# Semaphore naming in the relational and edge-network layers: table eviction, edge-attribute slot reuse and per-layer DVE chaining

A Trainium2 kernel in raw Bass, reviewed for correctness before it was run.

## The reference

~~~python
import numpy as np
import jax
import jax.numpy as jnp
def _softmax(x, axis=-1):
    return jax.nn.softmax(x, axis=axis)
def _gelu(x):
    return jax.nn.gelu(x, approximate=True)
def _silu(x):
    return jax.nn.silu(x)
def _sigmoid(x):
    return jax.nn.sigmoid(x)
def _layernorm(x, axis=-1, eps=1e-05):
    m = jnp.mean(x, axis=axis, keepdims=True)
    v = jnp.var(x, axis=axis, keepdims=True)
    return (x - m) / jnp.sqrt(v + eps)
def _scatter_add(tgt, idx, src, axis=0):
    return tgt.at[idx].add(src)
def _segment_sum(src, seg, n):
    return jax.ops.segment_sum(src, seg, n)
kernel_name = 'mk_gnn_preln_d4_gnn_r16_60fa2c'
def setup_inputs(seed: int=0):
    np.random.seed(seed)
    _w = jnp.asarray
    def _rec_inputs():
        import jax
        import jax.numpy as jnp
        _gk = jax.random.key(seed)
        x = -0.0007083 + 1.001 * jax.random.normal(jax.random.fold_in(_gk, 1), (6250, 16), jnp.float32)
        _s = jax.random.randint(jax.random.fold_in(_gk, 2), (100000,), 0, 6250, jnp.int32)
        _d = jax.random.randint(jax.random.fold_in(_gk, 3), (100000,), 0, 6250, jnp.int32)
        _loop = jnp.arange(6250, dtype=jnp.int32)
        src = jnp.concatenate([_s, _d, _loop])
        dst = jnp.concatenate([_d, _s, _loop])
        _o = jnp.argsort(dst, stable=True)
        src = src[_o]
        dst = dst[_o]
        edge_attr_16 = -3.57403e-05 + 0.999761 * jax.random.normal(jax.random.fold_in(_gk, 12), (206250, 16), jnp.float32)
        edge_attr_8 = -0.00010739 + 0.99994 * jax.random.normal(jax.random.fold_in(_gk, 13), (206250, 8), jnp.float32)
        edge_type_90 = jax.random.randint(jax.random.fold_in(_gk, 15), (206250,), 0, 90, jnp.int32)
        return (x, src, dst, edge_attr_16, edge_attr_8, edge_type_90)
    x, src, dst, edge_attr_16, edge_attr_8, edge_type_90 = _rec_inputs()
    def _L0_gnn_setup():
        import jax, jax.numpy as jnp
        import numpy as np
        N_NODES = 9375
        N_EDGES = 300000
        def gcn_conv(x, W, b, src, dst, n_nodes):
            h = x @ W
            ones = jnp.ones(dst.shape[0], dtype=h.dtype)
            deg = jax.ops.segment_sum(ones, dst, num_segments=n_nodes)
            dinv = jnp.where(deg > 0, jax.lax.rsqrt(deg), 0.0)
            norm = dinv[src] * dinv[dst]
            msgs = h[src] * norm[:, None]
            out = jax.ops.segment_sum(msgs, dst, num_segments=n_nodes)
            return out + b
        key = jax.random.key(seed)
        k1, k2, k3, k4 = jax.random.split(key, 4)
        x = jax.random.normal(k1, (N_NODES, 16), dtype=jnp.float32)
        edge_index = jax.random.randint(k2, (2, N_EDGES), 0, N_NODES, dtype=jnp.int64)
        W1 = jax.random.normal(k3, (16, 32), dtype=jnp.float32) * (1.0 / np.sqrt(16))
        b1 = jnp.zeros((32,), dtype=jnp.float32)
        W2 = jax.random.normal(k4, (32, 16), dtype=jnp.float32) * (1.0 / np.sqrt(32))
        b2 = jnp.zeros((16,), dtype=jnp.float32)
        return {'x': x, 'edge_index': edge_index, 'W1': W1, 'b1': b1, 'W2': W2, 'b2': b2}
    _L0_gnn_all = _L0_gnn_setup()
    _L0_gnn_in = {k: v for k, v in _L0_gnn_all.items() if k in ('W1', 'b1', 'W2', 'b2')}
    del _L0_gnn_all
    def _L1_gnn_setup():
        import jax, jax.numpy as jnp
        import numpy as np
        N_NODES = 1875
        N_EDGES = 18750
        IN_FEATS = 16
        OUT_FEATS = 16
        EDGE_DIM = 16
        key = jax.random.key(seed)
        ks = jax.random.split(key, 8)
        feat = jax.random.normal(ks[0], (N_NODES, IN_FEATS), dtype=jnp.float32)
        efeat = jax.random.normal(ks[1], (N_EDGES, EDGE_DIM), dtype=jnp.float32)
        W_msg = jax.random.normal(ks[2], (EDGE_DIM, IN_FEATS * OUT_FEATS), dtype=jnp.float32) * 0.1
        b_msg = jnp.zeros((IN_FEATS * OUT_FEATS,), dtype=jnp.float32)
        W_attn = jax.random.normal(ks[3], (EDGE_DIM, IN_FEATS * OUT_FEATS), dtype=jnp.float32) * 0.1
        b_attn = jnp.zeros((IN_FEATS * OUT_FEATS,), dtype=jnp.float32)
        src = jax.random.randint(ks[4], (N_EDGES,), 0, N_NODES, dtype=jnp.int32)
        dst = jax.random.randint(ks[5], (N_EDGES,), 0, N_NODES, dtype=jnp.int32)
        return {'feat': feat, 'efeat': efeat, 'W_msg': W_msg, 'b_msg': b_msg, 'W_attn': W_attn, 'b_attn': b_attn, 'src': src, 'dst': dst}
    _L1_gnn_all = _L1_gnn_setup()
    _L1_gnn_in = {k: v for k, v in _L1_gnn_all.items() if k in ('W_msg', 'b_msg', 'W_attn', 'b_attn')}
    del _L1_gnn_all
    def _L2_gnn_setup():
        import jax, jax.numpy as jnp
        import numpy as np
        N, E, IN, OUT, R, B = (3125, 50000, 16, 16, 90, 30)
        key = jax.random.key(seed)
        ks = jax.random.split(key, 9)
        h = jax.random.normal(ks[0], (N, IN), dtype=jnp.float32)
        he = jax.random.normal(ks[1], (E, IN), dtype=jnp.float32)
        Ws = jax.random.normal(ks[2], (OUT, IN), dtype=jnp.float32) * 0.1
        Wa = jax.random.normal(ks[3], (1, 3 * OUT), dtype=jnp.float32) * 0.1
        weight = jax.random.normal(ks[4], (B, IN, OUT), dtype=jnp.float32) * 0.1
        w_comp = jax.random.normal(ks[5], (R, B), dtype=jnp.float32) * 0.1
        src = jax.random.randint(ks[6], (E,), 0, N)
        dst = jax.random.randint(ks[7], (E,), 0, N)
        rel_type = jax.random.randint(ks[8], (E,), 0, R)
        return {'h': h, 'he': he, 'Ws': Ws, 'Wa': Wa, 'weight': weight, 'w_comp': w_comp, 'src': src, 'dst': dst, 'rel_type': rel_type}
    _L2_gnn_all = _L2_gnn_setup()
    _L2_gnn_in = {k: v for k, v in _L2_gnn_all.items() if k in ('Ws', 'Wa', 'weight', 'w_comp')}
    del _L2_gnn_all
    def _L3_gnn_setup():
        import jax, jax.numpy as jnp
        import numpy as np
        N_NODES = 6250
        N_EDGES = 100000
        IN_DIM = 16
        OUT_DIM = 16
        EDGE_DIM = 8
        key = jax.random.key(seed)
        ks = jax.random.split(key, 7)
        x = jax.random.normal(ks[0], (N_NODES, IN_DIM), dtype=jnp.float32)
        edge_attr = jax.random.normal(ks[1], (N_EDGES, EDGE_DIM), dtype=jnp.float32)
        root_w = jax.random.normal(ks[2], (IN_DIM, OUT_DIM), dtype=jnp.float32) * 0.1
        root_b = jax.random.normal(ks[3], (OUT_DIM,), dtype=jnp.float32) * 0.1
        edge_w = jax.random.normal(ks[4], (EDGE_DIM, OUT_DIM * IN_DIM), dtype=jnp.float32) * 0.1
        edge_b = jax.random.normal(ks[5], (OUT_DIM * IN_DIM,), dtype=jnp.float32) * 0.1
        edge_index = jax.random.randint(ks[6], (2, N_EDGES), 0, N_NODES, dtype=jnp.int64)
        return {'x': x, 'edge_attr': edge_attr, 'root_w': root_w, 'root_b': root_b, 'edge_w': edge_w, 'edge_b': edge_b, 'edge_index': edge_index}
    _L3_gnn_all = _L3_gnn_setup()
    _L3_gnn_in = {k: v for k, v in _L3_gnn_all.items() if k in ('root_w', 'root_b', 'edge_w', 'edge_b')}
    del _L3_gnn_all
    return {'x': x, 'src': src, 'dst': dst, 'edge_attr_16': edge_attr_16, 'edge_attr_8': edge_attr_8, 'edge_type_90': edge_type_90, 'L0_gnn_W1': _L0_gnn_in['W1'], 'L0_gnn_b1': _L0_gnn_in['b1'], 'L0_gnn_W2': _L0_gnn_in['W2'], 'L0_gnn_b2': _L0_gnn_in['b2'], 'L1_gnn_W_msg': _L1_gnn_in['W_msg'], 'L1_gnn_b_msg': _L1_gnn_in['b_msg'], 'L1_gnn_W_attn': _L1_gnn_in['W_attn'], 'L1_gnn_b_attn': _L1_gnn_in['b_attn'], 'L2_gnn_Ws': _L2_gnn_in['Ws'], 'L2_gnn_Wa': _L2_gnn_in['Wa'], 'L2_gnn_weight': _L2_gnn_in['weight'], 'L2_gnn_w_comp': _L2_gnn_in['w_comp'], 'L3_gnn_root_w': _L3_gnn_in['root_w'], 'L3_gnn_root_b': _L3_gnn_in['root_b'], 'L3_gnn_edge_w': _L3_gnn_in['edge_w'], 'L3_gnn_edge_b': _L3_gnn_in['edge_b']}
def reference(x, src, dst, edge_attr_16, edge_attr_8, edge_type_90, L0_gnn_W1, L0_gnn_b1, L0_gnn_W2, L0_gnn_b2, L1_gnn_W_msg, L1_gnn_b_msg, L1_gnn_W_attn, L1_gnn_b_attn, L2_gnn_Ws, L2_gnn_Wa, L2_gnn_weight, L2_gnn_w_comp, L3_gnn_root_w, L3_gnn_root_b, L3_gnn_edge_w, L3_gnn_edge_b):
    import jax
    import jax.numpy as jnp
    def _L0_gnn_ref(x, edge_index, W1, b1, W2, b2):
        import jax, jax.numpy as jnp
        import numpy as np
        N_NODES = 9375
        N_EDGES = 300000
        def gcn_conv(x, W, b, src, dst, n_nodes):
            h = x @ W
            ones = jnp.ones(dst.shape[0], dtype=h.dtype)
            deg = jax.ops.segment_sum(ones, dst, num_segments=n_nodes)
            dinv = jnp.where(deg > 0, jax.lax.rsqrt(deg), 0.0)
            norm = dinv[src] * dinv[dst]
            msgs = h[src] * norm[:, None]
            out = jax.ops.segment_sum(msgs, dst, num_segments=n_nodes)
            return out + b
        n = x.shape[0]
        loops = jnp.arange(n, dtype=edge_index.dtype)
        src = jnp.concatenate([edge_index[0], loops])
        dst = jnp.concatenate([edge_index[1], loops])
        h = jax.nn.relu(gcn_conv(x, W1, b1, src, dst, n))
        out = gcn_conv(h, W2, b2, src, dst, n)
        return out
    def _L1_gnn_ref(feat, efeat, W_msg, b_msg, W_attn, b_attn, src, dst):
        import jax, jax.numpy as jnp
        import numpy as np
        N_NODES = 1875
        N_EDGES = 18750
        IN_FEATS = 16
        OUT_FEATS = 16
        EDGE_DIM = 16
        N, in_f = feat.shape
        E = efeat.shape[0]
        w_m = (efeat @ W_msg + b_msg).reshape(E, in_f, -1)
        w_a = (efeat @ W_attn + b_attn).reshape(E, in_f, -1)
        h_src = feat[src][:, :, None]
        e1 = w_m * h_src
        e2 = w_a * h_src
        seg_max = jax.ops.segment_max(e2, dst, num_segments=N)
        ex = jnp.exp(e2 - seg_max[dst])
        denom = jax.ops.segment_sum(ex, dst, num_segments=N)
        attn = ex / denom[dst]
        ft = jax.ops.segment_sum(e1 * attn, dst, num_segments=N)
        return ft.sum(axis=1)
    def _L2_gnn_ref(h, he, Ws, Wa, weight, w_comp, src, dst, rel_type):
        import jax, jax.numpy as jnp
        import numpy as np
        N, E, IN, OUT, R, B = (3125, 50000, 16, 16, 90, 30)
        n_nodes, in_dim = h.shape
        num_bases, _, out_dim = weight.shape
        num_rels = w_comp.shape[0]
        V = weight.reshape(in_dim, num_bases, out_dim)
        W_rel = jnp.matmul(w_comp, V).reshape(num_rels, in_dim, out_dim)
        h_src = h[src]
        z_src = h_src @ Ws.T
        z_dst = h[dst] @ Ws.T
        z_e = he @ Ws.T
        e = jnp.concatenate([z_src, z_e, z_dst], axis=1) @ Wa.T
        msg = jnp.einsum('ei,eio->eo', h_src, W_rel[rel_type]) * e
        h_out = jax.ops.segment_sum(msg, dst, num_segments=n_nodes)
        return h_out
    def _L3_gnn_ref(x, edge_attr, root_w, root_b, edge_w, edge_b, edge_index):
        import jax, jax.numpy as jnp
        import numpy as np
        N_NODES = 6250
        N_EDGES = 100000
        IN_DIM = 16
        OUT_DIM = 16
        EDGE_DIM = 8
        src = edge_index[0]
        dst = edge_index[1]
        weights = (edge_attr @ edge_w + edge_b).reshape(-1, OUT_DIM, IN_DIM)
        msg = jnp.einsum('eoi,ei->eo', weights, x[src])
        out = x @ root_w + root_b
        out = out.at[dst].add(msg)
        return out
    edge_index = jnp.stack([src, dst])
    h = jnp.maximum(_layernorm(x, axis=-1), 0.0)
    x = x + _L0_gnn_ref(h, edge_index, L0_gnn_W1, L0_gnn_b1, L0_gnn_W2, L0_gnn_b2)
    h = jnp.maximum(_layernorm(x, axis=-1), 0.0)
    x = x + _L1_gnn_ref(h, edge_attr_16, L1_gnn_W_msg, L1_gnn_b_msg, L1_gnn_W_attn, L1_gnn_b_attn, src, dst)
    h = jnp.maximum(_layernorm(x, axis=-1), 0.0)
    x = x + _L2_gnn_ref(h, edge_attr_16, L2_gnn_Ws, L2_gnn_Wa, L2_gnn_weight, L2_gnn_w_comp, src, dst, edge_type_90)
    h = jnp.maximum(_layernorm(x, axis=-1), 0.0)
    x = x + _L3_gnn_ref(h, edge_attr_8, L3_gnn_root_w, L3_gnn_root_b, L3_gnn_edge_w, L3_gnn_edge_b, edge_index)
    return x
_drawn_inputs = setup_inputs
def setup_inputs(seed=0):
    import zlib
    import numpy as np
    out = dict(_drawn_inputs(seed))
    spreads = {'L0_gnn_b1': (0.0, 0.1),
     'L0_gnn_b2': (0.0, 0.1),
     'L1_gnn_b_msg': (0.0, 0.1),
     'L1_gnn_b_attn': (0.0, 0.34)}
    factors = {'L3_gnn_root_b': 4.061}
    for name, (base, spread) in spreads.items():
        noise = np.random.default_rng([zlib.crc32(name.encode()), seed]).standard_normal(out[name].shape)
        drawn = base * np.exp(spread * noise) if base else spread * noise
        out[name] = jnp.asarray(drawn.astype(out[name].dtype))
    for name, factor in factors.items():
        out[name] = (out[name] * factor).astype(out[name].dtype)
    return out
~~~

## The kernel before

This version failed with a data race:

~~~text
RaceCondition: Single-core race (core 0)
READ(arena) without proper synchronization with prior op WRITE(arena) which is DVE instruction #9146, but this READ is only synchronized with DVE instructions through #9145.
Prior Instruction I-8646 : DVE TensorTensor wait:S[n_g0]>=28000 out=[dt.float32@arena_set+15200:[[35600, 125], [1, 50]]] in=[dt.float32@arena_set+16:[[35600, 125], [17, 50]], dt.float32@gate_e_set:[[1650, 125], [1, 50]]] op=AluOpType.add  update:S[rel_dve]++1
Current Instruction I-8648 : DVE TensorTensor wait:S[rel_dve]>=1 out=[dt.float32@arena_set+14400:[[35600, 125], [1, 800]]] in=[dt.float32@arena_set:[[35600, 125], [17, 50], [1, 16]], dt.float32@arena_set+15200:[[35600, 125], [1, 50], [0, 16]]] op=AluOpType.mult  update:S[rel_dve]++1
~~~

Parts that the change does not touch are left out, as marked.

~~~python
import concourse.bass as bass
from concourse import mybir
from contextlib import ExitStack
N, E, F = 6250, 206250, 16
P = 125
C = E // P
J = N // P
R = 90
NB = 30
D8 = 8
BL = 50
NBL = C // BL
HALF = (NBL - 1) // 2
B1 = 10
NB1 = C // B1
HALF1 = (NB1 - 1) // 2
SUB = 33
SUBW = C // SUB
CH = F * F
ROW = 3 * CH
KX = 6 * F + 3
TW = F + 1
PW = F * D8 + F
BIG = 1e38
FAR = 1.0e6
EPS = 1e-5
NARROW = ("conv1", "conv2", "rel", "nn")
WIDTH = {"conv1": F, "conv2": F, "rel": 2 * F, "nn": F}
GROW = {"conv1": F, "conv2": F, "rel": TW, "nn": PW}
def graph_layers(nc, A, out):
    f32, i32, bf16 = mybir.dt.float32, mybir.dt.int32, mybir.dt.bfloat16
    ALU, ACT, AX = mybir.AluOpType, mybir.ActivationFunctionType, mybir.AxisListType
    X = AX.X
    ctx = ExitStack()
    with ctx:
        def sb(name, shape, dt=f32):
            return ctx.enter_context(nc.sbuf_tensor(name, shape, dt))
        def dram(name, shape, dt=f32):
            return nc.dram_tensor(name, shape, dt).ap()
        sems = {}
        def S(name):
            if name not in sems:
                sems[name] = ctx.enter_context(nc.semaphore(name))
            return sems[name]
        total = {"i0": 16 * (HALF + 1), "i1": 16 * HALF, "g0": 16 * BL * (HALF + 1), "g1": 16 * BL * HALF,
                 "r0": 16 * (HALF + 1), "r1": 16 * HALF, "used": NBL, "run": NBL, "hg": 16, "hs": 16,
                 "ns": 16 * J, "merged": 1, "tt": 1, "cs": 1, "cb": 1}
        def upto(L, key, value):
            return value + NARROW.index(L) * total[key]
        x = sb("x", [P, J, F])
# ... lines 51 to 93 left out
        G = ar(0, 2 * BL * PW)
        o = 2 * BL * PW
        V = ar(o, BL * 2 * F); o += BL * 2 * F
        TM = ar(o, BL * F * D8); o += BL * F * D8
        SR = ar(o, 2 * BL * 2 * F); o += 2 * BL * 2 * F
        EA = ar(o, 2 * BL * F); o += 2 * BL * F
# ... lines 100 to 105 left out
        XS = ar(o, 2 * B1 * ROW).rearrange("p (s t c) -> p s t c", s=2, t=B1); o += 2 * B1 * ROW
        EE = ar(o, B1 * 2 * CH).rearrange("p (t i c) -> p t i c", t=B1, i=F); o += B1 * 2 * CH
        GH = ar(o, 2 * B1 * F).rearrange("p (s t f) -> p s t f", s=2, t=B1); o += 2 * B1 * F
        XT = arena[0:KX, o:o + 2 * B1 * P // 2].bitcast(bf16).rearrange("p (s c) -> p s c", s=2); o += B1 * P
        W6 = arena[0:KX, o:o + CH].bitcast(bf16); o += CH
        KR = ar(o, 2 * 2 * B1).rearrange("p (s t k) -> p s t k", s=2, k=2); o += 4 * B1
        END = ar(o, 2 * B1).bitcast(i32).rearrange("p (s t) -> p s t", s=2); o += 2 * B1
        SRC1 = ar(o, 2 * B1).bitcast(i32).rearrange("p (s t) -> p s t", s=2); o += 2 * B1
        DC = ar(o, CH); o += CH
        SC = ar(o, 2 * CH).rearrange("p (a c) -> p a c", a=2); o += 2 * CH
        CT = arena[:, o:o + 6 * P].rearrange("p (a c) -> p a c", a=6); o += 6 * P
        YT = arena[:, o:o + 6 * 126].rearrange("p (a c) -> p a c", a=6); o += 6 * 126
        FT = arena[:, o:o + 4 * P].rearrange("p (a c) -> p a c", a=4); o += 4 * P
        CB = ar(o, ROW); o += ROW
        HG = ar(o, ROW); o += ROW
        HM = ar(o, 3 * CH).rearrange("p (a c) -> p a c", a=3); o += 3 * CH
# ... lines 122 to 125 left out
        NODE = ar(0, 2 * 5 * ROW).rearrange("p (s j c) -> p s j c", s=2, j=5)
# ... lines 127 to 142 left out
        TR = arena[0:P, 0:4 * R * TW].rearrange("p (s c) -> p s c", s=4)
        TP = arena[0:P, 0:J * (PW + F)].rearrange("p (j c) -> p j c", j=J)
        HT32 = arena[0:2 * F, 0:J * P]
        NS = ar(20000, J * 2 * F)
        PS = ctx.enter_context(nc.psum_tensor("PS", [128, 4096], f32))
# ... lines 148 to 159 left out
        d_run = {k: dram(f"d_run_{k}", [E, WIDTH[k]]) for k in NARROW}
        d_tab = {"conv1": d_h, "conv2": dram("d_h2", [N, F]), "rel": d_rel, "nn": d_nn}
        d_feat = dram("d_feat", [N, F])
        d_index = {"conv1": A["src"], "conv2": A["src"], "rel": d_irel, "nn": A["src"]}
        def nodes(t):
            return t.rearrange("(p j) f -> p (j f)", p=P)
# ... lines 166 to 182 left out
        def _(sp):
# ... lines 184 to 206 left out
            sp.wait_ge(S("sub"), 1)
            sp.dma_start(d_sub, subi).then_inc(S("d_sub"), 16)
            sp.wait_ge(S("d_sub"), 16)
            sp.dma_start(small[0:1, 400:400 + P].bitcast(i32), d_sub[:, 0:1].rearrange("p a -> a p"),
                         allow_slow_non_contiguous=True).then_inc(S("l_bnd"), 16)
            sp.wait_ge(S("zero"), 1)
            for n in range(10):
                sp.dma_start(nodes(d_soft)[:, n * 3840:(n + 1) * 3840], zero).then_inc(S("d_zero"), 16)
            sp.wait_ge(S("krs"), 1)
            sp.dma_start(edges_w(d_kr), KR0.rearrange("p c k -> p (c k)")).then_inc(S("d_idx"), 16)
            sp.dma_start(edges(d_iend), iend).then_inc(S("d_idx"), 16)
            sp.dma_start(edges(d_irel), irel).then_inc(S("d_idx"), 16)
            sp.wait_ge(S("rp"), 1)
            sp.dma_start(nodes(d_rp[0:N, :]), rp[:, :]).then_inc(S("d_rp"), 16)
            sp.dma_start(d_rp[N:N + 1, :], hv[0:1, 3:4]).then_inc(S("d_rp"), 16)
            sp.wait_ge(S("d_rp"), 32)
            sp.dma_start(rpn[:, :], nodes(d_rp[1:N + 1, :])).then_inc(S("l_rpn"), 16)
            sp.wait_ge(S("endpos"), 1)
            sp.dma_start(nodes(d_end), endpos[:, :]).then_inc(S("d_end"), 16)
            sp.wait_ge(S("h_conv1"), 1)
            sp.dma_start(nodes(d_h), flat(h)).then_inc(S("tab_conv1"), 16)
            sp.wait_ge(S("d_idx"), 48)
            sp.wait_ge(S("d_zero"), 160)
            def narrow(L):
                index = edges(d_index[L])
                def step(b, s, k, first):
                    if not first:
                        sp.wait_ge(S(f"n_g{s}"), upto(L, f"g{s}", 16 * BL * k))
                    sp.dma_start(src_slot[:, s, :], index[:, bass.ds(b * BL, BL)]).then_inc(S(f"n_i{s}"), 16)
                    if L == "conv1":
                        if not first:
                            sp.wait_ge(S("split"), b - 1)
                        sp.dma_start(EA[:, s * BL * F:(s + 1) * BL * F],
                                     ea16[:, bass.ds(b * (BL * F), BL * F)]).then_inc(S(f"ea16_{s}"), 16)
                    if L == "nn":
                        if not first:
                            sp.wait_ge(S("nn_used"), b - 1)
                        sp.dma_start(EA[:, s * BL * D8:(s + 1) * BL * D8],
                                     ea8[:, bass.ds(b * (BL * D8), BL * D8)]).then_inc(S(f"ea8_{s}"), 16)
                blocks(step, HALF, sp.Fori)
            narrow("conv1")
            sp.wait_ge(S("h_conv2"), 1)
            sp.dma_start(nodes(d_tab["conv2"]), flat(h)).then_inc(S("tab_conv2"), 16)
            sp.wait_ge(S("n_g0"), 16 * BL * (HALF + 1))
            sp.wait_ge(S("n_g1"), 16 * BL * HALF)
            narrow("conv2")
            sp.wait_ge(S("conv2_nodes"), 1)
            for n, k in enumerate(("attn", "msg")):
                w = W1F.rearrange("p (i a o) -> p i a o", i=F, a=2)[:, :, n, :]
                sp.dma_start(w[0:F], A[f"L1_gnn_W_{k}"].rearrange("k (i o) -> k i o", i=F)).then_inc(S("l_w1"), 16)
                sp.dma_start(w[F:F + 1], A[f"L1_gnn_b_{k}"].rearrange("(a i o) -> a i o", a=1, i=F)).then_inc(S("l_w1"), 16)
            sp.wait_ge(S("w1_parts"), 3)
            for n, part in enumerate((0, 1, 2, 0, 1, 0)):
                sp.dma_start(W6[n * F:(n + 1) * F, :], W1B[0:F, part, :]).then_inc(S("l_w6"), 16)
            for part in range(3):
                sp.dma_start(W6[6 * F + part:6 * F + part + 1, :], W1B[F:F + 1, part, :]).then_inc(S("l_w6"), 16)
            sp.wait_ge(S("h_soft"), 1)
            sp.dma_start(nodes(d_feat), flat(h)).then_inc(S("tab_soft"), 16)
            sp.wait_ge(S("x6_0"), 16 * (5 * HALF + 3))
            sp.wait_ge(S("x6_1"), 16 * (5 * HALF + 2))
            def soft(b, s, k, first):
                if not first:
                    sp.wait_ge(S(f"soft_g{s}"), 16 * B1 * k)
                sp.dma_start(SRC1[:, s, :], edges(A["src"])[:, bass.ds(b * B1, B1)]).then_inc(S(f"soft_i{s}"), 16)
                if not first:
                    sp.wait_ge(S("soft_done"), b - 1)
                sp.dma_start(KR[:, s], edges_w(d_kr)[:, bass.ds(b * (2 * B1), 2 * B1)].rearrange("p (t k) -> p t k", k=2))\
                    .then_inc(S(f"soft_k{s}"), 16)
                sp.dma_start(XT[:, s, :], d_x6[:, bass.ds(b * (B1 * P), B1 * P)]).then_inc(S(f"soft_x{s}"), 16)
                if not first:
                    sp.wait_ge(S(f"soft_s{s}"), 16 * B1 * k)
                sp.dma_start(END[:, s, :], edges(d_iend)[:, bass.ds(b * B1, B1)]).then_inc(S(f"soft_e{s}"), 16)
            blocks(soft, HALF1, sp.Fori)
            sp.wait_ge(S("soft_heads"), 16)
            for n in range(J // 5):
                if n >= 2:
                    sp.wait_ge(S("soft_n"), n - 1)
                sp.dma_start(NODE[:, n % 2].rearrange("p j c -> p (j c)"),
                             nodes(d_soft)[:, n * 5 * ROW:(n + 1) * 5 * ROW]).then_inc(S(f"soft_l{n % 2}"), 16)
            sp.wait_ge(S("wrel"), 1)
            sp.dma_start(d_w.rearrange("a r o -> r a o"), small[0:R, 640:896].rearrange("r (a o) -> r a o", a=F))\
                .then_inc(S("d_w"), 16)
            sp.wait_ge(S("d_w"), 16)
            sp.dma_start(wk[:, :].rearrange("i (r c) -> i r c", c=TW)[:, :, 0:F],
                         d_w.rearrange("a r o -> (a r o)").rearrange("(r i o) -> i r o", i=F, o=F)).then_inc(S("l_wk"), 16)
            for j in range(J):
                sp.wait_ge(S("rel_act"), 2 * (j + 1))
                sp.wait_ge(S("rel_dve"), j + 1)
                sp.dma_start(d_rel.rearrange("(p j r) c -> p j (r c)", p=P, j=J)[:, j, :], TR[:, j % 4, :])\
                    .then_inc(S(f"rel_t{j % 4}"), 16)
            for s in range(4):
                sp.wait_ge(S(f"rel_t{s}"), 16 * ((J - s + 3) // 4))
            narrow("rel")
            sp.wait_ge(S("rel_nodes"), 1)
            for k in range(D8):
                sp.dma_start(wk[:, 0:F * D8].rearrange("i (o k) -> i o k", k=D8)[:, :, k:k + 1],
                             A["L3_gnn_edge_w"][k, :].rearrange("(o i) -> i o", i=F).unsqueeze(2), allow_slow_non_contiguous=True).then_inc(S("l_w3"), 16)
            sp.dma_start(wk[:, F * D8:PW].unsqueeze(2), A["L3_gnn_edge_b"].rearrange("(o i) -> i o", i=F).unsqueeze(2), allow_slow_non_contiguous=True).then_inc(S("l_w3"), 16)
            sp.dma_start(wk[:, PW:PW + F], A["L3_gnn_root_w"]).then_inc(S("l_w3"), 16)
            sp.wait_ge(S("nn_rows"), 1)
            sp.dma_start(d_nn.rearrange("(p j) c -> p j c", p=P), TP[:, :, 0:PW]).then_inc(S("tab_nn"), 16)
            sp.wait_ge(S("tab_nn"), 16)
            narrow("nn")
            sp.wait_ge(S("x_out"), 1)
            sp.dma_start(nodes(out), flat(x)).then_inc(S("out"), 16)
            sp.wait_ge(S("out"), 16)
        @block.gpsimd
        def _(gp):
            gp.memset(prevd[0:1, 0:1], -1)
            gp.memset(zero, 0.0).then_inc(S("zero"), 1)
            gp.memset(poolw[:, :], 0.0).then_inc(S("pw"), 1)
            gp.iota(qi[:, :], pattern=[[1, J]], base=0, channel_multiplier=J).then_inc(S("iota"), 1)
            gp.memset(ident[:, :], 0.0).then_inc(S("id"), 1)
            gp.wait_ge(S("id"), 1)
            gp.affine_select(out=ident[:, :], in_=ident[:, :], compare_op=ALU.not_equal, fill=1.0,
                             base=0, pattern=[[-1, 128]], channel_multiplier=1).then_inc(S("id"), 1)
            gp.iota(small[0:P, 600:601].bitcast(i32), pattern=[[1, 1]], base=C, channel_multiplier=C).then_inc(S("iota"), 1)
            def gather(dst, table, index, sem):
                gp.indirect_dma_start(out=dst, out_offset=None, in_=table,
                                      in_offset=bass.IndirectOffsetOnAxis(ap=index, axis=0)).then_inc(S(sem), 16)
            def scatter(table, index, src, sem):
                gp.indirect_dma_start(out=table, out_offset=bass.IndirectOffsetOnAxis(ap=index, axis=0), in_=src,
                                      in_offset=None, bounds_check=table.shape[0] - 1, oob_is_err=False).then_inc(S(sem), 16)
            tick = [1]
# ... lines 331 to 344 left out
            def narrow(L):
                W = GROW[L]
                g = G[:, 0:2 * BL * W].rearrange("p (s t w) -> p s t w", s=2, t=BL)
                base = tick[0]
                def step(b, s, k, first):
                    gp.wait_ge(S(f"n_i{s}"), upto(L, f"i{s}", 16 * (k + 1)))
                    if not first:
                        gp.wait_ge(S("n_used"), upto(L, "used", b - 1))
                    hold(b + base)
                    for t in range(BL):
# ... lines 355 to 357 left out
                w = WIDTH[L]
                gp.wait_ge(S("n_r0"), upto(L, "r0", 16 * (HALF + 1)))
                gp.wait_ge(S("n_r1"), upto(L, "r1", 16 * HALF))
                gather(headb[:, 0:w], d_run[L], head_pos[:, :], "n_hg")
                gp.wait_ge(S("n_merged"), upto(L, "merged", 1))
                scatter(d_run[L], head_row[:, :], headb[:, 0:w], "n_hs")
                gp.wait_ge(S("n_hs"), upto(L, "hs", 16))
                for j in range(J):
                    gather(NS[:, j * w:(j + 1) * w], d_run[L], endpos[:, j:j + 1], "n_ns")
# ... lines 367 to 427 left out
            gp.wait_ge(S("tab_nn"), 16)
            narrow("nn")
        @block.scalar
        def _(act):
# ... lines 432 to 443 left out
            def narrow(L):
                store = store_runs(L)
                def step(b, s, k, first):
                    act.wait_ge(S("n_run"), upto(L, "run", b + 1))
                    store(b, s)
                    if L == "conv1":
                        for g in range(5):
                            i = 5 * s + g
                            act.wait_ge(S("x6_tr"), 5 * b + g + 1)
                            if not first or i >= 2:
                                act.wait_ge(S(f"x6_{i % 2}"), 80 * k + 16 * (i // 2))
                            bank = PS[0:KX, (i % 2) * 1024:(i % 2) * 1024 + B1 * 64].bitcast(bf16)\
                                .rearrange("p (t c) -> p t c", t=B1)
                            act.activation(X6T[:, i % 2, :].rearrange("p (t c) -> p t c", t=B1), bank[:, :, 0:P],
                                           ACT.Copy).then_inc(S("x6_ev"), 1)
                            act.wait_ge(S("x6_ev"), 5 * b + g + 1)
# ... lines 460 to 495 left out
            for j in range(J):
                for n in range(2):
                    act.wait_ge(S("rel_mm"), 3 * j + n + 1)
                    if j >= 4:
                        act.wait_ge(S(f"rel_t{j % 4}"), 16 * (j // 4))
                    bank = 1024 + ((3 * j + n) % 6) * 512
                    act.activation(TR[:, j % 4, n * 510:(n + 1) * 510], PS[0:P, bank:bank + 510], ACT.Copy)\
                        .then_inc(S("rel_act"), 1)
            narrow("rel")
# ... lines 505 to 510 left out
            for n in range((J + 2) // 3):
                act.wait_ge(S("nn_mm"), n + 1)
                w = min(3, J - 3 * n)
                bank = 1024 + (n % 2) * 512
                ins = act.activation(TP[:, 3 * n:3 * n + w, :],
                                     PS[0:P, bank:bank + w * (PW + F)].rearrange("p (j c) -> p j c", j=w), ACT.Copy)
                ins.then_inc(S("nn_ev"), 1)
            act.wait_ge(S("nn_ev"), (J + 2) // 3)
            act.activation(tmp2[:, :, :], TP[:, :, PW:PW + F], ACT.Copy).then_inc(S("nn_rows"), 1)
            narrow("nn")
        @block.tensor
        def _(pe):
# ... lines 523 to 539 left out
            def carries(L, slot):
                w = WIDTH[L]
                pe.wait_ge(S("n_run"), upto(L, "run", NBL))
                tail = SR[:, slot * BL * w:(slot + 1) * BL * w].rearrange("p (t f) -> p t f", f=w)[:, BL - 1, :]
                pe.transpose(PS[0:w, 3072:3072 + P], tail, ident[0:P, 0:P]).then_inc(S("n_tt"), 1)
                pe.wait_ge(S("n_cs"), upto(L, "cs", 1))
                pe.transpose(PS[0:P, 3584:3584 + w], carryT[0:w, 0:P], ident[0:w, 0:w]).then_inc(S("n_cb"), 1)
            def node_transposes(sem, ready):
# ... lines 548 to 555 left out
            def split_tr(b, s, k, first):
                pe.wait_ge(S("split"), b + 1)
                for g in range(5):
                    i = 5 * s + g
                    if not first or i >= 2:
                        pe.wait_ge(S("x6_ev"), 5 * b + g - 1)
                    bank = PS[0:KX, (i % 2) * 1024:(i % 2) * 1024 + B1 * 64].bitcast(bf16)\
                        .rearrange("p (t c) -> p t c", t=B1)
                    for t in range(B1):
                        ins = pe.transpose(bank[:, t, 0:P], X6[:, g * B1 + t, 0:KX], identb[0:P, 0:P])
                    ins.then_inc(S("x6_tr"), 1)
            blocks(split_tr, HALF, pe.Fori)
# ... lines 568 to 579 left out
                at = 2048 + (j // 32) * 512 + (j % 32) * F
                ins = pe.matmul(PS[0:P, at:at + F], HT32[:, j * P:(j + 1) * P], w2[:, :], start=True, stop=True)
            ins.then_inc(S("conv2_in"), 1)
            carries("conv2", 0)
            pe.wait_ge(S("l_w6"), 16 * 9)
            def soft(b, s, k, first):
                pe.wait_ge(S(f"soft_x{s}"), 16 * (k + 1))
                for g, n in enumerate((4, 4, 2)):
                    bank = ((g + s) % 2) * 4
                    if not first or 3 * s + g >= 2:
                        pe.wait_ge(S("soft_prod"), 3 * b + g - 1)
                    for t in range(n):
                        c = 4 * g + t
                        ins = pe.matmul(PS[0:P, (bank + t) * 512:(bank + t + 1) * 512], XT[:, s, c * P:(c + 1) * P],
                                        W6[:, :], start=True, stop=True)
                    ins.then_inc(S("soft_mm"), 1)
            blocks(soft, HALF1, pe.Fori)
            pe.wait_ge(S("soft_done"), NB1)
            for a in range(6):
                ins = pe.transpose(PS[:, (a // 4) * 512 + (a % 4) * 128:(a // 4) * 512 + (a % 4) * 128 + P],
                                   XS[:, 0, B1 - 1, a * 128:(a + 1) * 128], ident[0:P, 0:P])
            ins.then_inc(S("ct"), 1)
            pe.wait_ge(S("cc"), 1)
            for a in range(6):
                ins = pe.transpose(PS[0:P, 1024 + a * 128:1024 + (a + 1) * 128], YT[:, a, 0:P], ident[:, :])
            ins.then_inc(S("cbk"), 1)
            node_transposes("t2", "h_rel")
            pe.wait_ge(S("l_wk"), 16)
            pe.wait_ge(S("wk_gate"), 1)
            pe.wait_ge(S("t2_ev"), (J + 3) // 4)
            for j in range(J):
                for n in range(3):
                    i = 3 * j + n
                    if j >= 2 and n < 2:
                        pe.wait_ge(S("rel_act"), 2 * (j - 2) + n + 1)
                    if j >= 2 and n == 2:
                        pe.wait_ge(S("rel_dve"), j - 1)
                    bank = 1024 + (i % 6) * 512
                    pe.matmul(PS[0:P, bank:bank + 510], nodeT[:, j * P:(j + 1) * P], wk[:, n * 510:(n + 1) * 510],
                              start=True, stop=True).then_inc(S("rel_mm"), 1)
            pe.wait_ge(S("rel_act"), 2 * J)
            pe.wait_ge(S("rel_dve"), J)
            carries("rel", 0)
            node_transposes("t3", "h_nn")
            pe.wait_ge(S("l_w3"), 16 * 10)
            pe.wait_ge(S("t3_ev"), (J + 3) // 4)
            for n in range((J + 2) // 3):
                if n >= 2:
                    pe.wait_ge(S("nn_ev"), n - 1)
                for j in range(3 * n, min(3 * n + 3, J)):
                    at = 1024 + (n % 2) * 512 + (j % 3) * (PW + F)
                    ins = pe.matmul(PS[0:P, at:at + PW + F], nodeT[:, j * P:(j + 1) * P], wk[:, 0:PW + F],
                                    start=True, stop=True)
                ins.then_inc(S("nn_mm"), 1)
            carries("nn", 0)
        @block.vector
        def _(dve):
            v = nc.vector
            count = [0]
            def link(ins):
                count[0] += 1
                ins.then_inc(S("dve"), 1)
                dve.wait_ge(S("dve"), count[0])
            def bc(ap, n):
                return ap.unsqueeze(2).broadcast_to([ap.shape[0], ap.shape[1], n])
            def mid(ap, n):
                return ap.unsqueeze(1).broadcast_to([ap.shape[0], n, ap.shape[1]])
            v.memset(nextd[:, C - 1:C], -1)
            link(v.memset(ones[:, :], 1.0))
            link(v.memset(hv[:, 3:4], float(E)))
            dve.wait_ge(S("pw"), 1)
            v.memset(small[0:P, 620:621], 0.0).then_inc(S("cst"), 1)
            dve.wait_ge(S("id"), 2)
            v.tensor_copy(identb[:, :], ident[:, :])
            dve.wait_ge(S("l_dst"), 16)
            v.tensor_copy(subi, dsti.rearrange("p (k w) -> p k w", w=SUBW)[:, :, 0]).then_inc(S("sub"), 1)
            dve.wait_ge(S("iota"), 2)
            link(v.tensor_copy(ncol[:, :], qi[:, :]))
# ... lines 658 to 742 left out
            def narrow(L):
# ... lines 744 to 747 left out
                sc = V[:, BL * F:BL * F + BL]
                own = S(f"{L}_dve")
                def step(b, s, k, first):
                    dve.wait_ge(S(f"n_g{s}"), upto(L, f"g{s}", 16 * BL * (k + 1)))
                    if not first or b > 0:
                        dve.wait_ge(S("n_run"), upto(L, "run", b))
                    if not first:
                        dve.wait_ge(S(f"n_r{s}"), upto(L, f"r{s}", 16 * k))
                    if L == "rel":
                        v.tensor_tensor(sc, g[:, s, :, F], gate_e[:, bass.ds(b * BL, BL)], ALU.add).then_inc(own, 1)
                        dve.wait_ge(own, 2 * b + 1)
                        v.tensor_tensor(m, g[:, s, :, 0:F], bc(sc, F), ALU.mult).then_inc(own, 1)
                        dve.wait_ge(own, 2 * b + 2)
                    if L == "nn":
                        tm = TM.rearrange("p (t c k) -> p t c k", t=BL, k=D8)
                        dve.wait_ge(S(f"ea8_{s}"), 16 * (k + 1))
                        e8 = EA[:, s * BL * D8:(s + 1) * BL * D8].rearrange("p (t k) -> p t k", k=D8)
                        v.tensor_tensor(tm, g[:, s, :, 0:F * D8].rearrange("p t (c k) -> p t c k", k=D8),
                                        e8.unsqueeze(2).broadcast_to([P, BL, F, D8]), ALU.mult).then_inc(own, 1)
                        dve.wait_ge(own, 3 * b + 1)
                        v.tensor_reduce(m, tm, X, ALU.add).then_inc(own, 1)
                        dve.wait_ge(own, 3 * b + 2)
                        v.tensor_tensor(m, m, g[:, s, :, F * D8:PW], ALU.add).then_inc(own, 1)
                        dve.wait_ge(own, 3 * b + 3)
                    kb = keep[:, bass.ds(b * BL, BL)]
                    for f in range(w):
                        if L == "rel":
                            data = m[:, :, f] if f < F else g[:, s, :, f - F]
                        else:
                            data = m[:, :, f] if L == "nn" else g[:, s, :, f]
                        zero_start = first and s == 0
                        ins = v.tensor_tensor_scan(r[:, s, :, f], kb, data,
                                                   0.0 if zero_start else r[:, 1 - s, BL - 1:BL, f], ALU.mult, ALU.add)
                    ins.then_inc(S("n_run"), 1)
                    dve.wait_ge(S("n_run"), upto(L, "run", b + 1))
                    v.memset(small[0:1, 624:625], 0.0).then_inc(S("n_used"), 1)
                    if L == "nn":
                        v.memset(small[0:1, 625:626], 0.0).then_inc(S("nn_eu"), 1)
                    if L == "conv1":
                        dve.wait_ge(S(f"ea16_{s}"), 16 * (k + 1))
                        if not first or b > 0:
                            dve.wait_ge(S("x6_tr"), 5 * b)
                        a = EA[:, s * BL * F:(s + 1) * BL * F].rearrange("p (t f) -> p t f", f=F)
                        n = [0]
                        def own_link(i):
                            n[0] += 1
                            i.then_inc(own, 1)
                            dve.wait_ge(own, 9 * b + n[0])
                        own_link(v.tensor_copy(X6[:, :, 0:F], a))
                        v.tensor_copy(X6[:, :, F:3 * F].rearrange("p t (a f) -> p t a f", a=2),
                                      X6[:, :, 0:F].unsqueeze(2).broadcast_to([P, BL, 2, F]))
                        own_link(v.tensor_tensor(r1, a, X6[:, :, 0:F], ALU.subtract))
                        own_link(v.tensor_copy(X6[:, :, 3 * F:4 * F], r1))
                        own_link(v.tensor_copy(X6[:, :, 4 * F:5 * F], X6[:, :, 3 * F:4 * F]))
                        own_link(v.tensor_tensor(r2, r1, X6[:, :, 3 * F:4 * F], ALU.subtract))
                        own_link(v.tensor_copy(X6[:, :, 5 * F:6 * F], r2))
                        own_link(v.memset(X6[:, :, 6 * F:6 * F + 4], 1.0))
                        own_link(v.tensor_tensor(r1, a, mid(gv, BL), ALU.mult))
                        own_link(v.tensor_reduce(gate_e[:, bass.ds(b * BL, BL)], r1, X, ALU.add))
                        v.memset(small[0:1, 626:627], 0.0).then_inc(S("split"), 1)
                        dve.wait_ge(S("split"), b + 1)
                blocks(step, HALF, dve.Fori)
                link(v.memset(carryT[:, 0:1], 0.0))
                dve.wait_ge(S("n_tt"), upto(L, "tt", 1))
                link(v.tensor_copy(small[0:w, 920:920 + P], PS[0:w, 3072:3072 + P]))
                link(v.tensor_tensor_scan(carryT[0:w, 1:P + 1], runT[0:w, :], small[0:w, 920:920 + P], 0.0,
                                          ALU.mult, ALU.add))
                v.memset(small[0:1, 627:628], 0.0).then_inc(S("n_cs"), 1)
                dve.wait_ge(S("n_cb"), upto(L, "cb", 1))
                dve.wait_ge(S("n_hg"), upto(L, "hg", 16))
                v.tensor_tensor(headb[:, 0:w], headb[:, 0:w], PS[0:P, 3584:3584 + w], ALU.add).then_inc(S("n_merged"), 1)
                dve.wait_ge(S("n_ns"), upto(L, "ns", 16 * J))
                ns = NS[:, 0:J * w].rearrange("p (j c) -> p j c", j=J)
                link(v.tensor_tensor(ns, ns, bc(has[:, :], w), ALU.mult))
# ... lines 822 to 852 left out
            LINKS = 3 + B1 + (B1 - 1) + 3 + 1 + 1 + 1 + B1
            own = S("soft_dve")
            def soft(b, s, k, first):
# ... lines 856 to 865 left out
                for g, m in enumerate((4, 4, 2)):
                    bank = ((g + s) % 2) * 2048
                    dve.wait_ge(S("soft_mm"), 3 * b + g + 1)
                    v.tensor_tensor(EE[:, 4 * g:4 * g + m].rearrange("p t i c -> p (t i) c"),
                                    PS[0:P, bank:bank + m * 512].rearrange("p (a c) -> p a c", c=2 * F),
                                    bc(GH[:, s, 4 * g:4 * g + m, :].rearrange("p t i -> p (t i)"), 2 * F),
                                    ALU.mult).then_inc(S("soft_prod"), 1)
# ... lines 873 to 925 left out
                for n in (2, 4):
                    link(v.tensor_tensor(CT[:, n + a, :], CT[:, n + a, :], FT[:, 2 + a, :], ALU.mult))
                    link(v.tensor_tensor_scan(YT[:, n + a, 1:P + 1], FT[:, a, :], CT[:, n + a, :], 0.0, ALU.mult, ALU.add))
            v.memset(small[0:1, 637:638], 0.0).then_inc(S("cc"), 1)
            dve.wait_ge(S("cbk"), 1)
            link(v.tensor_copy(CB, PS[0:P, 1024:1024 + ROW]))
            dve.wait_ge(S("soft_hg"), 16)
            link(v.tensor_tensor(HM[:, 2, :], HG[:, 0:CH], CB[:, 0:CH], ALU.max))
            v.tensor_tensor(HM[:, 0, :], HG[:, 0:CH], HM[:, 2, :], ALU.subtract)
            link(v.tensor_tensor(HM[:, 1, :], CB[:, 0:CH], HM[:, 2, :], ALU.subtract))
            v.memset(small[0:1, 638:639], 0.0).then_inc(S("hd"), 1)
            dve.wait_ge(S("he"), 1)
            for part, m in ((HG, 0), (CB, 1)):
                two = part[:, CH:ROW].rearrange("p (a c) -> p a c", a=2)
                link(v.tensor_tensor(two, two, mid(HM[:, m, :], 2), ALU.mult))
            link(v.tensor_tensor(HG[:, CH:ROW], HG[:, CH:ROW], CB[:, CH:ROW], ALU.add))
            v.tensor_copy(HG[:, 0:CH], HM[:, 2, :]).then_inc(S("soft_merged"), 1)
            for n in range(J // 5):
                dve.wait_ge(S(f"soft_l{n % 2}"), 16 * (n // 2 + 1))
                rows = NODE[:, n % 2]
                link(v.tensor_scalar(rows[:, :, 0:CH], rows[:, :, CH:2 * CH], 1e-30, None, ALU.max))
                link(v.reciprocal(rows[:, :, 0:CH], rows[:, :, 0:CH]))
                link(v.tensor_tensor(rows[:, :, 0:CH], rows[:, :, 0:CH], rows[:, :, 2 * CH:ROW], ALU.mult))
                v.tensor_reduce(tmp[:, 5 * n:5 * n + 5, :], rows[:, :, 0:CH].rearrange("p j (i o) -> p j o i", i=F),
                                X, ALU.add).then_inc(S("soft_n"), 1)
                dve.wait_ge(S("soft_n"), n + 1)
            link(v.tensor_tensor(x[:, :, :], x[:, :, :], tmp[:, :, :], ALU.add))
            norm("ln3", "h_rel")
            v.memset(small[0:1, 639:640], 0.0).then_inc(S("wk_gate"), 1)
            link(v.tensor_tensor(tmp[:, :, :], h[:, :, :], mid(gdst[:, :], J), ALU.mult))
            link(v.tensor_reduce(qf[:, :], tmp[:, :, :], X, ALU.add))
            for j in range(J):
                dve.wait_ge(S("rel_mm"), 3 * j + 3)
                if j >= 4:
                    dve.wait_ge(S(f"rel_t{j % 4}"), 16 * (j // 4))
                bank = 1024 + ((3 * j + 2) % 6) * 512
                v.tensor_copy(TR[:, j % 4, 1020:1530], PS[0:P, bank:bank + 510]).then_inc(S("rel_dve"), 1)
            for s in range(4):
                dve.wait_ge(S(f"rel_t{s}"), 16 * ((J - s + 3) // 4))
            ns = narrow("rel")
            link(v.tensor_tensor(tmp[:, :, :], ns[:, :, F:2 * F], bc(qf[:, :], F), ALU.mult))
            link(v.tensor_tensor(tmp[:, :, :], tmp[:, :, :], ns[:, :, 0:F], ALU.add))
            v.tensor_tensor(x[:, :, :], x[:, :, :], tmp[:, :, :], ALU.add).then_inc(S("rel_nodes"), 1)
            dve.wait_ge(S("rel_nodes"), 1)
            norm("ln4", "h_nn")
            dve.wait_ge(S("nn_rows"), 1)
            link(v.tensor_tensor(x[:, :, :], x[:, :, :], tmp2[:, :, :], ALU.add))
            link(v.tensor_tensor(x[:, :, :], x[:, :, :], mid(bias[:, 1, :], J), ALU.add))
            dve.wait_ge(S("tab_nn"), 16)
            ns = narrow("nn")
            v.tensor_tensor(x[:, :, :], x[:, :, :], ns, ALU.add).then_inc(S("x_out"), 1)
_OUTS = [((N, F), 'float32')]
def kernel(**inputs):
    import numpy as _np
    import concourse.bacc as _bacc
    from concourse import mybir as _mybir
    from concourse.bass_utils import run_bass_kernel_spmd as _run
    nc = _bacc.Bacc("TRN2", target_bir_lowering=False, num_devices=1)
    arrays, args = {}, {}
    for name in sorted(inputs):
        a = _np.ascontiguousarray(inputs[name])
        arrays[f"in_{name}"] = a
        args[name] = nc.dram_tensor(f"in_{name}", a.shape, _mybir.dt.from_np(a.dtype), kind="ExternalInput").ap()
    out = nc.dram_tensor("out_0", _OUTS[0][0], _mybir.dt.float32, kind="ExternalOutput").ap()
    graph_layers(nc, args, out)
    r = _run(nc, [arrays], core_ids=[0])
    return r.results[0]["out_0"]
~~~

## The change

The change gives the relational table eviction its own semaphore, `rel_evd`. That leaves `rel_dve` to the DVE chain inside `narrow("rel")`, whose waits count from zero. It also makes the loader of `edge_attr_8` blocks wait on `n_used`, the block-consumed count that DVE already raises in every narrow layer. The extra `nn_eu` marker, which nothing visible waits on, is removed.

~~~diff
--- before.py
+++ after.py
@@ -239,9 +239,9 @@
                         sp.dma_start(EA[:, s * BL * F:(s + 1) * BL * F],
                                      ea16[:, bass.ds(b * (BL * F), BL * F)]).then_inc(S(f"ea16_{s}"), 16)
                     if L == "nn":
                         if not first:
-                            sp.wait_ge(S("nn_used"), b - 1)
+                            sp.wait_ge(S("n_used"), upto(L, "used", b - 1))
                         sp.dma_start(EA[:, s * BL * D8:(s + 1) * BL * D8],
                                      ea8[:, bass.ds(b * (BL * D8), BL * D8)]).then_inc(S(f"ea8_{s}"), 16)
                 blocks(step, HALF, sp.Fori)
             narrow("conv1")
@@ -290,9 +290,9 @@
             sp.dma_start(wk[:, :].rearrange("i (r c) -> i r c", c=TW)[:, :, 0:F],
                          d_w.rearrange("a r o -> (a r o)").rearrange("(r i o) -> i r o", i=F, o=F)).then_inc(S("l_wk"), 16)
             for j in range(J):
                 sp.wait_ge(S("rel_act"), 2 * (j + 1))
-                sp.wait_ge(S("rel_dve"), j + 1)
+                sp.wait_ge(S("rel_evd"), j + 1)
                 sp.dma_start(d_rel.rearrange("(p j r) c -> p j (r c)", p=P, j=J)[:, j, :], TR[:, j % 4, :])\
                     .then_inc(S(f"rel_t{j % 4}"), 16)
             for s in range(4):
                 sp.wait_ge(S(f"rel_t{s}"), 16 * ((J - s + 3) // 4))
@@ -612,14 +612,14 @@
                     i = 3 * j + n
                     if j >= 2 and n < 2:
                         pe.wait_ge(S("rel_act"), 2 * (j - 2) + n + 1)
                     if j >= 2 and n == 2:
-                        pe.wait_ge(S("rel_dve"), j - 1)
+                        pe.wait_ge(S("rel_evd"), j - 1)
                     bank = 1024 + (i % 6) * 512
                     pe.matmul(PS[0:P, bank:bank + 510], nodeT[:, j * P:(j + 1) * P], wk[:, n * 510:(n + 1) * 510],
                               start=True, stop=True).then_inc(S("rel_mm"), 1)
             pe.wait_ge(S("rel_act"), 2 * J)
-            pe.wait_ge(S("rel_dve"), J)
+            pe.wait_ge(S("rel_evd"), J)
             carries("rel", 0)
             node_transposes("t3", "h_nn")
             pe.wait_ge(S("l_w3"), 16 * 10)
             pe.wait_ge(S("t3_ev"), (J + 3) // 4)
@@ -780,10 +780,8 @@
                                                    0.0 if zero_start else r[:, 1 - s, BL - 1:BL, f], ALU.mult, ALU.add)
                     ins.then_inc(S("n_run"), 1)
                     dve.wait_ge(S("n_run"), upto(L, "run", b + 1))
                     v.memset(small[0:1, 624:625], 0.0).then_inc(S("n_used"), 1)
-                    if L == "nn":
-                        v.memset(small[0:1, 625:626], 0.0).then_inc(S("nn_eu"), 1)
                     if L == "conv1":
                         dve.wait_ge(S(f"ea16_{s}"), 16 * (k + 1))
                         if not first or b > 0:
                             dve.wait_ge(S("x6_tr"), 5 * b)
@@ -958,9 +956,9 @@
                 dve.wait_ge(S("rel_mm"), 3 * j + 3)
                 if j >= 4:
                     dve.wait_ge(S(f"rel_t{j % 4}"), 16 * (j // 4))
                 bank = 1024 + ((3 * j + 2) % 6) * 512
-                v.tensor_copy(TR[:, j % 4, 1020:1530], PS[0:P, bank:bank + 510]).then_inc(S("rel_dve"), 1)
+                v.tensor_copy(TR[:, j % 4, 1020:1530], PS[0:P, bank:bank + 510]).then_inc(S("rel_evd"), 1)
             for s in range(4):
                 dve.wait_ge(S(f"rel_t{s}"), 16 * ((J - s + 3) // 4))
             ns = narrow("rel")
             link(v.tensor_tensor(tmp[:, :, :], ns[:, :, F:2 * F], bc(qf[:, :], F), ALU.mult))
~~~

## The check

The check is the build for the chip, then a run in the instruction-level simulator with its race detector on. The run must end, and the outputs must be finite and agree with the reference within bounds. The ways it can end:

A. it passes
B. a data race: two accesses to the same memory (SBUF, PSUM or DRAM) that nothing orders, a PSUM bank conflict among them
C. a semaphore race: a wait that different increments can meet, or an increment or clear that is not ordered with a wait and can change what the wait sees
D. deadlock or hang: instructions wait on each other for ever, whether the build finds the cycle, the simulator stops, or the run times out
E. NaN or inf turns up in an output or on the way
F. wrong values: finite, but they differ from the reference by more than the check allows
G. a read of memory that was never written or still holds another tile's data, or an access out of bounds
H. the build refuses the kernel: no space, an operand or instruction that the hardware rules do not allow, or a check of the builder such as low-precision accumulation
I. the chip stops the program with an error

## The review, before the run

The constants are J=50, NBL=33, HALF=16 and BL=50. The earlier run reached block 0 of `narrow("rel")`: its `n_g0` wait was 28000 = 2·13600 + 800. So the build, conv1, conv2, the softmax layer and the table eviction had already run without a report. What is newly exercised is the rest of rel, all of nn, and the final comparison.

**`rel_dve`.** The 50 eviction increments previously sat in the same semaphore as `own = S(f"{L}_dve")`, so `2 * b + 1` was already met. In the code shown, only the two `then_inc(own, 1)` per block now raise it, and the waits are 2b+1 and 2b+2. `sc` is complete before the multiply reads it, and `m` before the scans read it. The next block's overwrite of `m` comes after `n_run` has been waited for. Safe.

**`rel_evd`.** DVE raises it 50 times.
- SP waits for j+1 before storing `TR[:, j % 4, :]`.
- PE waits for j-1 before reusing the bank of i-6, which was eviction j-2, so the count is right.
- PE waits for J before `carries`, which writes banks 6 and 7.
- All three visible users were renamed. A leftover `rel_dve` wait in the omitted lines would matter, but none is visible.
- The final `rel_t` counts, 13, 13, 12 and 12, match the stores.

**EA slots in nn.** The old wait on `nn_used` had no visible producer, so it would have hung at b=2. The new wait is `upto("nn","used",b-1)` = 99+b-1. Block b reuses the slot of block b-2, whose `n_used` increment brings the total to 99+b-1. That increment follows the `n_run` wait, hence the EA read. There is no cycle: block b-2 needs only loads and gathers issued earlier. `ea8_0` ends at 17·16 and `ea8_1` at 16·16. Two loads on one of these semaphores are never in flight together.

**nn DVE chain.** There are three `nn_dve` increments per block, with waits 3b+1 to 3b+3. They cover tm to reduce, reduce to the bias add, and the bias add to the scans. Removing the `nn_eu` memset leaves nothing waiting on it in the visible code.

**Arena overlays.**
- G occupies 0–14400, V to 16000, TM to 22400, SR to 25600 and EA to 27200. TP uses 0–8000 and NS starts at 20000, inside TM.
- TP against G: gpsimd waits for `tab_nn`. That DMA follows `nn_rows`, so both TP readers are finished.
- NS against TM: the end gathers follow `n_merged`, after every TM read. The rel reads of NS are linked before nn starts.

**PSUM.** The nn matmuls alternate banks 2 and 3 behind `nn_ev >= n-1`, and 3·160=480 columns fit one bank. There are 17 groups on both sides.

**`wk` reload.** SP waits for `rel_nodes`, so the rel matmuls have finished. Ten DMAs match `16 * 10`. Columns 0–160 are all written. Interleaved writes, there in runs of 16 elements, already passed for `W1F`.

**Cumulative counts.** `n_g0` ends at 4·13600=54400. Waits of that size are in the unchanged program, which already built.

**Semantics.** The relational weights go through `(a r o)` to `(r i o)`, which reproduces the reference's unusual reshape. The destination gate is factored out through `qf` and the unweighted second half of the 32 columns. For nn, `wk[i, o*8+k] = edge_w[k, o*16+i]`, plus edge bias and root weight, matches the einsum. The root output and bias are added to `x` once.

**Least trusted.** The first is the rel carry path at width 32: `runT[0:w, :]` must hold valid flags on 32 rows, and conv used only 16. Its setup is not shown. The second is numerical agreement, since the earlier run never reached the output. `norm`, `hold`, the softmax body and the end of `narrow` are also out of view. No visible line contradicts them, and most of them ran before the earlier stop.

Chances: A 58%, B 10%, C 3%, D 6%, E 4%, F 13%, G 4%, H 1%, I 1%.

Forecast: A

## The result

The version passed the check.

## Why

The earlier failure decides the central point. Its DVE instruction waited on `S[n_g0]>=28000`. With a `g0` total of 16·50·17 = 13600, that is 2·13600 + 800, so it belongs to block 0 of `narrow("rel")`. The following multiply waited on `S[rel_dve]>=1`, but the 50 table evictions had already raised `rel_dve`. The wait was met before the add had written `sc`, and the detector reported the read.

**The chain in rel.** With evictions on `rel_evd`, the visible raises of `rel_dve` are two per block, 66 over 33 blocks. `dve.wait_ge(own, 2 * b + 1)` therefore needs this block's add, and `dve.wait_ge(own, 2 * b + 2)` needs its multiply. The wait on `n_run` at the end of a block guards the next writes of `sc` and `m`.

**The evictions.** All visible users moved together. `sp.wait_ge(S("rel_evd"), j + 1)` guards the store of a `TR` slot. `pe.wait_ge(S("rel_evd"), j - 1)` guards the PSUM bank that eviction j-2 read, because banks repeat every six matmuls. `pe.wait_ge(S("rel_evd"), J)` guards bank 7 before `carries`; bank 6, which ScalarE evicts, is guarded by `pe.wait_ge(S("rel_act"), 2 * J)`.

A forgotten rename in the PE loop would deadlock (not run). In code order, PE at j=2, n=2 would wait for `rel_dve >= 1` before its ninth matmul. DVE at j=2 waits for `rel_mm >= 9`, and raises `rel_dve` only later, in `narrow("rel")`. PE would wait for DVE and DVE for PE.

**The attribute slots in nn.** The old `nn_used` had no visible producer, so unless an omitted line raises it SP would have waited for ever at its first guarded reload (not run). `n_used` rises once per block in all four narrow layers, and `upto` adds 3·33 = 99 for nn. Block b waits for 99 + b - 1, the count reached when block b-2 is consumed, and that block used the same slot. DVE raises it after waiting on `n_run`, so the read of `EA` is complete. A bare `b - 1` on `n_used` would already be met by the earlier layers, and the load could overwrite `EA` while DVE still read it (not run).

**The nn arithmetic chain.** Three raises per block match the waits 3b+1 to 3b+3. They order the product, the reduction, the bias add and the scans. Nothing visible waits on the removed `nn_eu`.

**Overlays.** Writing gathers into `G` over `TP` is held by `gp.wait_ge(S("tab_nn"), 16)`, which follows both readers of `TP`. `NS` at 20000 overlaps `TM`. Its gathers follow `n_merged`, by which time every block has finished with `TM`.

The pass also exercised the rel carry at width 32, the whole nn layer and the comparison, none of which the earlier run had completed. It does not separate the edits: no run shown has only one of them. Nor does it show how close the values came to the bounds. Setup of `runT`, `head_row` and `hold` is in omitted lines, so their correctness rests on the result.

## On a chip

The simulator pass does not show the kernel on a chip. The Trainium skill's DMA page says a scatter that repeats a destination index within one DMA keeps only one writer's data, and the lines that build `head_row` are omitted. Nothing shown reports a chip run.

## The review in hindsight

The forecast was right. The deciding step tied `n_g0` 28000 to block 0 of rel, then counted `rel_dve` from zero with only two raises per block. It paired this with a search for every visible user of the old name. Working out 99+b-1 for the `EA` slot settled the second change, where too low a threshold would leave the load unordered with DVE's read and too high a one could hang.

One step is incomplete. "block b-2 needs only loads and gathers issued earlier" omits the run stores: DVE also waits on `n_r{s}` before reusing a run slot. Those stores are issued by ScalarE after `n_run`, and the visible lines give them no dependence on the later attribute load. The conclusion that there is no cycle stands, but that edge should have been closed too. The rel carry at width 32, named as least trusted, turned out sound.

## What to carry to other kernels

When a semaphore name is built from a layer label, search for the same string used elsewhere, because earlier increments can make a wait that counts from zero pass too early. When splitting such a name, count raises and waits on every engine and move all users that belong to the new name together. When a guard is moved to a counter shared by several phases, include the earlier phases' total in the threshold. Check also that each waited semaphore has a producer.
